# A change to a kernel

A Trainium2 kernel in raw Bass. Each change is traced through the code before it is run; then its result is given, and at the end why.

## The inputs

From the reference program:

~~~python
kernel_name = 'mk_conv_seq_d2_conv_nchw32_r4_f5168c'
~~~

The reference program's inputs, by name, type and shape:

~~~text
x: float32 [16, 32, 32, 32]
L0_conv_w1: float32 [32, 32, 3, 3]
L0_conv_b1: float32 [32]
L0_conv_w2: float32 [32, 64, 3, 3]
L0_conv_b2: float32 [32]
L0_conv_w3: float32 [32, 96, 3, 3]
L0_conv_b3: float32 [32]
L0_conv_w4: float32 [32, 128, 3, 3]
L0_conv_b4: float32 [32]
L0_conv_w5: float32 [32, 160, 3, 3]
L0_conv_b5: float32 [32]
L0_conv_w6: float32 [32, 160, 3, 3]
L0_conv_b6: float32 [32]
L0_conv_H: float32 [32, 32]
L1_conv_w1: float32 [192, 32, 1, 1]
L1_conv_w2: float32 [192, 1, 3, 3]
L1_conv_w3: float32 [32, 192, 1, 1]
~~~

## The kernel

This version passes the check below. Parts that the changes do not touch are left out, as marked.

~~~python
import numpy as np
import concourse.bass as bass
from concourse import mybir
from contextlib import ExitStack
F32 = mybir.dt.float32
F32R = mybir.dt.float32r
F16 = mybir.dt.float16
BF16 = mybir.dt.bfloat16
ALU = mybir.AluOpType
ACT = mybir.ActivationFunctionType
AX = mybir.AxisListType
B, C, S = 16, 32, 32
PX = S * S
NP = 128
PAIRS = B // 2
BATCH = 4
NB = B // BATCH
# ... lines 18 to 22 left out
MAGIC = 12582912.0
# ... lines 24 to 27 left out
ROWS = 8
RUN = 2 * S
PITCH = RUN + 8
DSZ = ROWS * PITCH
HALO = PITCH
OWN_T, OWN_T2, HALO_M2, HALO_P4 = 0, 32, 64, 96
PH = S // 2
# ... lines 35 to 44 left out
def by_rows(pixels):
    return pixels.rearrange("p (a l b) -> p a b l", l=S, b=2)
# ... lines 47 to 52 left out
def dense_block(nc, x_res, x_pads, x_mix, w_conv, bias, w_mix, h_cols, h_rows, b6, w_int, ident_in, keep):
    with ExitStack() as ctx:
        def sb(name, shape, dt=F32):
            return ctx.enter_context(nc.sbuf_tensor(name, shape, dt))
        def sem(name):
            return ctx.enter_context(nc.semaphore(name))
        NM = 6
        ALONE = (2, 5)
        w_raw = sb("w_raw", [NP, NM, 3 * NP])
        w_hl = sb("w_hl", [NP, 2, NM, 3, NP], F32R)
        mix_hl = sb("mix_hl", [NP, 2, MIX], F32R)
        mix4_hl = sb("mix4_hl", [96, MIX], F32R)
        hc = sb("hc", [NP, 3, S])
        hr = sb("hr", [96, S])
        bias_sb = sb("bias_sb", [NP, 4])
        b6_sb = sb("b6_sb", [NP, 1])
        ident, ones = keep.ident, keep.ones
        w2_sum = sb("w2_sum", [NP, NG])
        stat, top, top_d, inv = sb("stat", [NP, 3]), sb("top", [3, 1]), sb("top_d", [3, 3]), sb("inv", [NP, 3])
# ... lines 72 to 77 stand in the diff
        Y = sb("Y", [NP, 2, 8, MIX])
        mix_raw = Y[:, 0, 0:2]
        Zt = sb("Zt", [96, 2, PX])
        St = sb("St", [NP, 2, PX // 4])
        xb = [sb(f"xb{p}", [NP, 2, PX // 4]) for p in range(2)]
        sums_ps = ctx.enter_context(nc.psum_tensor("sums_ps", [NP, 4, HALF], F32))
        mix_ps = ctx.enter_context(nc.psum_tensor("mix_ps", [NP, 4, HALF], F32))
        w_in = [sem(f"w_in{n}") for n in range(NM)]
        mix_in, h_in, c_in = sem("mix_in"), sem("h_in"), sem("c_in")
        w_hi, w_ready = sem("w_hi"), sem("w_ready")
        zeroed, fields_zeroed, ones_set = sem("zeroed"), sem("fields_zeroed"), sem("ones_set")
        w_quantised = sem("w_quantised")
        x_in = [[sem(f"x_in{p}{u}") for u in range(2)] for p in range(2)]
        x_hi = [sem(f"x_hi{u}") for u in range(2)]
        x_split = [sem(f"x_split{u}") for u in range(2)]
        x_used = [sem(f"x_used{u}") for u in range(2)]
        f0_in, f_in, f_hi, f_lo, x4_hi, x4_lo, x4_copied = [[sem(f"{n}{u}") for u in range(2)] for n in (
            "f0_in", "f_in", "f_hi", "f_lo", "x4_hi", "x4_lo", "x4_copied")]
        halo_in = {f: [sem(f"halo_in{f}{u}") for u in range(2)] for f in range(1, 4)}
# ... lines 97 to 102 stand in the diff
        y_done, y_out = sem("y_done"), sem("y_out")
        s1_begun, s1_done, zt_done = sem("s1_begun"), sem("s1_done"), sem("zt_done")
        s3_done, st_done, sum_done = sem("s3_done"), sem("st_done"), sem("sum_done")
        xb_in = [sem(f"xb_in{p}") for p in range(2)]
        mx_done = sem("mx_done")
        int_in, id_in, stat_ready, stat_turned = sem("int_in"), sem("id_in"), sem("stat_ready"), sem("stat_turned")
        top_ready, spread, chain = sem("top_ready"), sem("spread"), sem("chain")
        scales_ready = sem("scales_ready")
        def steps(eng, step):
            step(0, 0, -1)
            step(1, 1, 0)
            step(2, 0, 0)
            with eng.Fori(0, 2) as k:
                step(k * 2 + 3, 1, k + 1)
# ... lines 117 to 122 stand in the diff
            return conv_sums(s, u)[64:NP, (f - 1) // 2, :]
        def side_sums(s, u, f):
            if f == 4:
                return conv_sums(s, u)[:, 0, :]
            return sums_ps[:, 2 * u + 1, :] if is_first(s) else mix_ps[:, u, :]
        def banks(p, u):
            return sums_ps if not u and is_before_last(p) else mix_ps
        def is_first(s):
            return isinstance(s, int) and s == 0
        def has_finish(s):
            return not (isinstance(s, int) and s < 2)
        def is_second(s):
            return isinstance(s, int) and s == 1
        def is_last(s):
            return isinstance(s, int) and s == PAIRS
        def is_before_last(s):
            return isinstance(s, int) and s == PAIRS - 1
        def mixed(p, u):
            at = 0 if is_before_last(p) else PX // 4 * u
            return banks(p, u)[0:96, :, at:at + PX // 4] if is_before_last(p) else mix_ps[0:96, :, at:at + PX // 4]
        def no_next(s):
            return isinstance(s, int) and s >= PAIRS - 1
        block = ctx.enter_context(nc.Block())
        @block.sync
        def _(sp):
            def load_x(s, p):
                for u in range(2):
                    sp.dma_start(x_own[p][u][:].rearrange("c a n -> c (a n)"),
                                 x_pads[s * 2 + u]).then_inc(x_in[p][u], 16)
            def halos(s, f, u):
                sp.wait_ge(own_ready[u], s * 3 + f)
# ... lines 154 to 170 stand in the diff
            sp.dma_start(bias_sb[:], bias).then_inc(c_in, 16)
            for n in range(1, NM):
                sp.dma_start(w_raw[:, n, :], w_conv[:, n, :]).then_inc(w_in[n], 16)
            sp.dma_start(hc[:].rearrange("p d l -> p (d l)"), h_cols).then_inc(h_in, 16)
            sp.dma_start(hr[:], h_rows).then_inc(h_in, 16)
            sp.dma_start(mix_raw.rearrange("p k m -> p (k m)"), w_mix).then_inc(mix_in, 16)
            sp.dma_start(b6_sb[:], b6).then_inc(c_in, 16)
            sp.dma_start(ident[:], ident_in).then_inc(id_in, 16)
            def step(s, odd, batch):
                p = s - 1
                if is_last(s):
                    return
                if not no_next(s):
                    if not is_first(s):
                        for u in range(2):
                            sp.wait_ge(x_split[u], s)
                    load_x(s + 1, 1 - odd)
# ... lines 188 to 191 left out
                if is_first(s):
                    sp.wait_ge(w_ready, NM)
                    sp.dma_start(w_raw[:].rearrange("p n m -> p (n m)")[:, 0:W2], w_int).then_inc(int_in, 16)
# ... lines 195 to 202 left out
                sp.wait_ge(mx_done, p + GRANT)
                sp.dma_start(xb[odd][:].rearrange("p u n -> p (u n)"), x_res[s]).then_inc(xb_in[odd], 16)
            steps(sp, step)
        @block.gpsimd
        def _(pool):
            nc.gpsimd.memset(keep.magic[:], IN_BF16)
            nc.gpsimd.memset(keep.fields[:], 0.0).then_inc(fields_zeroed, 1)
            nc.gpsimd.memset(keep.minus_zero[:], -ZERO)
            nc.gpsimd.memset(keep.zero_pt[:], ZERO)
            nc.gpsimd.memset(keep.c2_most[:], 0.0)
            pool.wait_ge(w_quantised, 1)
            w_q = keep.w_q
            for g in range(NG):
                values = w_q[:, W3:WX].rearrange("p (g t) -> p g t", t=16)[:, g, :]
                nc.gpsimd.tensor_tensor(
                    out=keep.diag[:, g], in0=keep.blocks[:].unsqueeze(1).broadcast_to([NP, 16, C]),
                    in1=values.unsqueeze(2).broadcast_to([NP, 16, C]), op=ALU.mult)
            w3 = w_q[:, W1:W3].rearrange("p (g m) -> p g m", m=NP)
            for half in (0, 64):
                nc.gpsimd.tensor_copy(keep.w3_swap[:, :, half:half + 64], w3[:, :, 64 - half:NP - half])
# ... lines 223 to 251 stand in the diff
                if not is_first(s):
                    act.wait_ge(y_done, (s - 1) * 16 + 8 * (u + 1))
                nc.scalar.activation(F_hl[u][:, 0], F[u][:], ACT.Relu).then_inc(f_hi[u], 1)
            def high_4(s, u):
                act.wait_ge(added[u], s * 2 + 2)
                if not is_first(s):
# ... lines 258 to 269 stand in the diff
                n = p * 2 + u
                act.wait_ge(s1_done, p + GRANT)
                for g in groups:
                    act.wait_ge(y_done, n * 8 + g + 1)
                    nc.scalar.activation(Y[:, u, g], banks(p, u)[:, g % 4, 0:MIX], ACT.Copy).then_inc(y_out, 1)
            def high_x(s, odd, turn, us=(0, 1)):
                for u in us:
                    act.wait_ge(x_in[odd][u], turn * 16)
                    if not is_first(s):
                        act.wait_ge(x_used[u], s)
                    nc.scalar.activation(D[0][u][:, 0],
                                         x_own[odd][u][:], ACT.Copy)\
                        .then_inc(x_hi[u], 1)
            def high_w(n):
                act.wait_ge(w_in[n], 16)
                nc.scalar.activation(w_hl[:, 0, n].rearrange("p d m -> p (d m)"), w_raw[:, n, :],
                                     ACT.Copy).then_inc(w_hi, 1)
            def high_mix():
                act.wait_ge(mix_in, 16)
                nc.scalar.activation(mix_hl[:, 0], mix_raw[:, 0], ACT.Copy).then_inc(w_hi, 1)
                nc.scalar.activation(mix4_hl[:], mix_raw[0:96, 1], ACT.Copy).then_inc(w_hi, 1)
            high_x(0, 0, 1, (0,))
            high_w(0)
            high_x(0, 0, 1, (1,))
            high_w(1)
            high_w(2)
            act.wait_ge(c_in, 16)
            def step(s, odd, batch):
                p = s - 1
                if is_last(s):
                    take_mix(p, 0, range(4))
                    copy_4(1)
                    take_mix(p, 0, range(4, 8))
# ... lines 303 to 329 stand in the diff
                if not is_before_last(s):
                    copy_4(1)
            steps(act, step)
            act.wait_ge(sum_done, 2 * PAIRS - 2)
            for q in range(4):
                nc.scalar.activation(fields_phase(keep, NB - 1, 0, q), values_phase(keep, NB - 1, 0, q), ACT.Copy)
        @block.vector
# ... lines 337 to 360 stand in the diff
                add_second(s, f, u)
            def low_x(s, odd, u):
                dve.wait_ge(x_hi[u], s + 1)
                nc.vector.tensor_tensor(
                    out=D[0][u][:, 1], in0=x_own[odd][u][:],
                    in1=D[0][u][:, 0].bitcast(F32), op=ALU.subtract).then_inc(x_split[u], 1)
            def low_f(s, u):
                dve.wait_ge(f_hi[u], s + 1)
                nc.vector.scalar_tensor_tensor(out=F_hl[u][:, 1], in0=F[u][:], scalar=0.0,
                                               in1=F_hl[u][:, 0].bitcast(F32), op0=ALU.max,
                                               op1=ALU.subtract).then_inc(f_lo[u], 1)
            def low_4(s, u):
                dve.wait_ge(x4_hi[u], s + 1)
# ... lines 374 to 380 stand in the diff
                n = p * 2 + u
                dve.wait_ge(s1_done, p + (1 + GRANT + (u if is_before_last(p) else 0)))
                dve.wait_ge(s3_done, n + (GRANT - 1))
                nc.vector.transpose(
                    Zt[:, u, :].rearrange("p (o l) -> p o l", l=S),
                    mixed(p, u).rearrange("p j (g o) -> p o g j", o=C)).then_inc(zt_done, 1)
            def turn_back(p, u):
                dve.wait_ge(s3_done, p * 2 + u + (1 + GRANT))
                nc.vector.transpose(
                    St[:, u].rearrange("p (l i) -> p l i", i=C),
                    banks(p, u)[:, 2 + u, 0:PX // 4].rearrange("p (o l) -> p l o", o=C)).then_inc(st_done, 1)
            def add_up(p, u, odd, batch):
                m, pair = 2 * (1 - odd) + u, 1 - odd
                if u == 0:
                    dve.wait_ge(c_in, 32)
                    dve.wait_ge(xb_in[pair], (batch + 1) * 16)
# ... lines 397 to 399 left out
                for pi in range(2):
                    for a in range(2):
                        k = slice(64 * a, 64 * a + 64)
                        last = nc.vector.scalar_tensor_tensor(
                            out=keep.values[64 * pi:64 * pi + 64, batch, m, PH // 2 * a:PH // 2 * (a + 1), :],
                            in0=st[k, pi], scalar=b6_sb[k], in1=xt[k, pi], op0=ALU.add, op1=ALU.add)
                last.then_inc(sum_done, 1)
# ... lines 407 to 419 left out
            done = [0]
            def link(ins):
                done[0] += 1
                ins.then_inc(chain, 1)
                dve.wait_ge(chain, done[0])
# ... lines 425 to 442 left out
            def quantise_weights():
                w = w_raw[:].rearrange("p n m -> p (n m)")
                for n, (a, b) in enumerate(((0, W1), (W3, W2), (W1, W3))):
                    last = nc.vector.tensor_scalar(w[:, a:b], w[:, a:b], inv[:, n:n + 1], MAGIC,
                                                   ALU.mult, ALU.add)
                link(last)
                link(nc.vector.tensor_scalar(keep.w_q[:], w[:, 0:W2], MAGIC, None, ALU.subtract))
                w_q = keep.w_q
                link(nc.vector.tensor_reduce(w2_sum[:], w_q[:, WX:W2].rearrange("p (g t) -> p g t", t=9),
                                             AX.X, ALU.add))
                nc.vector.tensor_scalar(keep.w2_bias[:], w2_sum[:], -ZERO, None, ALU.mult)
                with nc.allow_low_precision("sums of at most 42, exact in bfloat16"):
                    nc.vector.tensor_reduce(keep.w3_sum[:], w_q[:, W1:W3].rearrange("p (g m) -> p m g", m=NP),
                                            AX.X, ALU.add)
                for q in range(4):
                    last = nc.vector.tensor_copy(keep.blocks[32 * q:32 * q + 32],
                                                 ident[32 * q:32 * q + 32, 32 * q:32 * q + 32])
                last.then_inc(w_quantised, 1)
            def clear_pads(f):
                for u in range(2):
                    d = D[f][u][:].bitcast(F32)
                    flat = d.rearrange("p h a n -> p h (a n)")
                    nc.vector.memset(d[0:64, :, :, 0:4], 0.0)
                    nc.vector.memset(d[0:64, :, :, PITCH - 4:PITCH], 0.0)
                    nc.vector.memset(flat[HALO_M2:HALO_M2 + 32, :, 0:HALO], 0.0)
# ... lines 468 to 477 stand in the diff
            nc.vector.memset(ones[:], 1.0).then_inc(ones_set, 1)
            clear_pads(1)
            low_w(0)
            low_x(0, 0, 0)
            low_x(0, 0, 1)
            low_w(1)
            low_w(2)
            clear_pads(2)
            clear_pads(3)
            dve.wait_ge(zeroed, 6)
            def low_mix():
                dve.wait_ge(w_hi, NM + 2)
                nc.vector.tensor_tensor(out=mix_hl[:, 1], in0=mix_raw[:, 0], in1=mix_hl[:, 0].bitcast(F32),
                                        op=ALU.subtract).then_inc(w_ready, 1)
                nc.vector.tensor_tensor(out=mix4_hl[64:96], in0=mix_raw[64:96, 1],
                                        in1=mix4_hl[64:96].bitcast(F32), op=ALU.subtract).then_inc(w_ready, 1)
            def step(s, odd, batch):
                p = s - 1
                before = 1 - odd, batch - odd
                if is_last(s):
                    turn_s1(p - 1, 1)
                    turn_back(p - 1, 0)
                    turn_back(p - 1, 1)
                    add_up(p - 1, 0, *before)
                    add_up(p - 1, 1, *before)
                    turn_s1(p, 0)
                    largest(p - 1, *before)
                    turn_back(p, 0)
                    add_up(p, 0, odd, batch)
                    largest_last(0)
                    turn_s1(p, 1)
                    turn_back(p, 1)
                    add_up(p, 1, odd, batch)
                    largest_last(1)
# ... lines 512 to 518 stand in the diff
                    for n in range(3, NM):
                        low_w(n)
# ... lines 521 to 529 stand in the diff
                if not no_next(s):
                    low_x(s + 1, 1 - odd, 0)
                    low_x(s + 1, 1 - odd, 1)
                if has_finish(s):
                    add_up(p - 1, 0, *before)
                if is_first(s):
                    weight_peaks()
                split(s, 3, 0)
                split(s, 3, 1)
                if is_first(s):
                    top_weights()
                if is_second(s):
                    quantise_weights()
                    dve.wait_ge(fields_zeroed, 1)
                if has_finish(s):
                    add_up(p - 1, 1, *before)
                    largest(p - 1, *before)
                    into_fields(*before)
                low_f(s, 0)
                low_f(s, 1)
                if is_first(s):
                    weight_scales()
# ... lines 552 to 558 stand in the diff
        @block.tensor
        def _(pe):
            pe.sem_inc(s3_done, GRANT)
            pe.sem_inc(s1_done, GRANT)
            def conv(s, u, f, n, bank, start):
                for d in range(3):
                    for h, (wp, xp) in enumerate(((0, 0), (0, 1), (1, 0))):
                        last = nc.tensor.matmul(conv_sums(s, u)[:, bank, :], w_hl[:, wp, n, d, :],
                                                D[f][u][:, xp, :, 4 * d:4 * d + RUN],
                                                start=start and d == 0 and h == 0,
                                                stop=d == 2 and h == 2, skip_group_check=True)
                return last
            def weights(s, n):
                if is_first(s):
                    pe.wait_ge(w_ready, n)
            def turn_peaks():
                pe.wait_ge(id_in, 16)
                pe.wait_ge(stat_ready, 1)
                pe.wait_ge(added[0], 1)
                nc.tensor.transpose(sums_ps[0:3, 1, 0:NP], stat[:], ident[:]).then_inc(stat_turned, 1)
            def spread_weights():
                pe.wait_ge(top_ready, 1)
                pe.wait_ge(added[1], 1)
                nc.tensor.matmul(sums_ps[:, 3, HALF - 3:HALF], ones[0:3, :], top_d[:], start=True, stop=True)\
                    .then_inc(spread, 1)
            def transform_ready():
                pe.wait_ge(h_in, 32)
                pe.wait_ge(w_ready, NM + 2)
            def conv0(s, u):
                pe.wait_ge(x_split[u], s + 1)
                if not is_first(s) and not is_second(s):
                    pe.wait_ge(added[u], s * 2)
                weights(s, 1)
                conv(s, u, 0, 0, 0, True).then_inc(conv0_done[u], 1)
            def conv0_on(s, u):
                weights(s, 2)
# ... lines 595 to 608 stand in the diff
                if not is_first(s):
                    pe.wait_ge(y_out, (s - 1) * 16 + (5 + u))
                conv_alone(s, u, 2, 2)
            def conv1(s, u):
                weights(s, 4)
                conv(s, u, 1, 3, 1, False)
            def conv2(s, u):
                pe.wait_ge(halo_in[2][u], (s + 1) * 32)
                weights(s, 5)
                conv(s, u, 2, 4, 1, False).then_inc(conv_done[u], 1)
            def conv3(s, u):
                pe.wait_ge(halo_in[3][u], (s + 1) * 32)
                conv_alone(s, u, 4, 5)
            def mix_ready(p, u):
                pe.wait_ge(f_lo[u], p + 1)
                if banks(p, u) is not sums_ps:
                    for done in (zt_done, st_done) if u else (zt_done,):
                        pe.wait_ge(done, p * 2 + GRANT)
            def mix_x4_ready(p, u):
                pe.wait_ge(x4_lo[u], p + 1)
                pe.wait_ge(x4_copied[u], p + 1)
            def mix_rows(p, u, g):
                h, k = g // 4, slice(NP * (g % 4), NP * (g % 4) + NP)
                if g >= 4:
                    pe.wait_ge(y_out, (p * 2 + u) * 8 + (g - 3))
                elif banks(p, u) is sums_ps and g % 2 == 0:
                    pe.wait_ge(added[g // 2], 2 * PAIRS)
                y = banks(p, u)[:, g % 4, 0:MIX]
                for n, (wp, xp) in enumerate(((0, 0), (0, 1), (1, 0))):
                    nc.tensor.matmul(y, F_hl[u][:, xp, h, k], mix_hl[:, wp],
                                     start=n == 0, stop=False, skip_group_check=True)
            def mix_x4(p, u, g):
                nc.tensor.matmul(banks(p, u)[:, g % 4, 0:MIX], X4[u][:, g // 4, NP * (g % 4):NP * (g % 4) + NP],
                                 mix4_hl[:], start=False, stop=True, skip_group_check=True).then_inc(y_done, 1)
# ... lines 643 to 648 left out
            def stage1(p, *us):
# ... lines 650 to 652 left out
                for d in range(3):
                    for j in range(4):
                        k = slice(32 * j, 32 * j + 32)
                        for dy in range(3):
                            at = 96 * d + 32 * dy
                            y = Y[k, us[0]:us[-1] + 1, :, at:at + 32].rearrange("k u g o -> k (u g) o")
                            last = nc.tensor.matmul(out[32 * dy:32 * dy + 32, j, 0:PX // 4 * len(us)], hc[k, d], y,
                                                    start=d == 0, stop=d == 2, skip_group_check=True)
                last.then_inc(s1_done, 1)
            def stage3(p, u):
                pe.wait_ge(zt_done, p * 2 + (u + 1 + GRANT))
                zt = Zt[:, u, :].rearrange("p (o q l) -> p q o l", q=4, o=C)
                for q in range(4):
                    last = nc.tensor.matmul(banks(p, u)[32 * q:32 * q + 32, 2 + u, 0:PX // 4], hr[:], zt[:, q],
                                            start=True, stop=True, skip_group_check=True)
                last.then_inc(s3_done, 1)
            def step(s, odd, batch):
                p = s - 1
                dct = not is_first(s)
# ... lines 672 to 698 left out
                if is_first(s):
# ... lines 700 to 705 left out
                else:
                    if is_second(s):
# ... lines 708 to 711 left out
                        for u in range(2):
                            pe.wait_ge(added[u], 2)
# ... lines 714 to 729 left out
                if is_first(s):
# ... lines 731 to 744 left out
def quantised_block(nc, out, keep):
# ... lines 746 to 748 left out
    with ExitStack() as ctx:
        def sb(name, shape, dt=F32):
            return ctx.enter_context(nc.sbuf_tensor("q_" + name, shape, dt))
        def sem(name):
            return ctx.enter_context(nc.semaphore("q_" + name))
# ... lines 754 to 760 left out
        I = sb("I", [NP, NG, NB, SLOT], F16)
# ... lines 762 to 768 left out
        ps = ctx.enter_context(nc.psum_tensor("ps", [NP, 8, HALF], F32))
# ... lines 770 to 787 left out
        def _(sp):
            for b in range(NB):
                for h in range(2):
                    sp.wait_ge(c3_out, 2 * b + h + 1)
                    at = slice(HALF * h, HALF * h + HALF)
                    sp.dma_start(out[b, :, at], res[:, b % 2, at]).then_inc(stored[b % 2][h], 16)
            for n in range(2):
                for h in range(2):
                    sp.wait_ge(stored[n][h], 16 * NB // 2)
        @block.scalar
        def _(act):
            act.sem_inc(c1_out, GRANT)
            act.sem_inc(c2_out, GRANT)
            for q in range(4):
                last = nc.scalar.activation(fields_phase(keep, NB - 1, 2, q), values_phase(keep, NB - 1, 2, q),
                                            ACT.Copy)
            last.then_inc(fields_ready, 1)
            act.wait_ge(fields_ready, 1)
            act.wait_ge(scale_ready, 1)
            nc.scalar.activation(xq[:, NB - 1, :], fields[:, NB - 1], ACT.Identity,
                                 bias=keep.magic[:], scale=sc[:, 0, 3:4]).then_inc(xq_act, 1)
            act.wait_ge(w1_bias_ready, 1)
            with act.Fori(0, NG // 2) as k:
                for j in C1_ACT:
                    act.wait_ge(c1_done, k * C1_TILES + (j + 1))
                    if j in C1_OFFSET:
                        nc.scalar.activation(c1_tile(by_two, k, j), c1_slot(ps, j), ACT.Relu).then_inc(c1_out, 1)
                    else:
                        nc.scalar.activation(c1_tile(by_two, k, j), c1_slot(ps, j), ACT.Relu,
                                             bias=w1_bias[:, bass.ts(k * 2 + c1_group(j), 1)]).then_inc(c1_out, 1)
            act.wait_ge(scale_ready, 2)
            with act.Fori(0, NG) as g:
                for b in range(NB):
                    act.wait_ge(c2_done, g * NB + (b + 1))
                    nc.scalar.activation(I[:, g, b, 0:PX], ps[:, 2 * b:2 * b + 2].rearrange("p k n -> p (k n)"),
                                         ACT.Relu, bias=keep.w2_bias[:, bass.ts(g, 1)]).then_inc(c2_out, 1)
            act.wait_ge(scale_ready, 3)
            for b in range(NB):
                mine = slice(5 if b == 0 else 4, NG)
                nc.scalar.activation(Iq[:, mine, b, 0:PX], I[:, mine, b, 0:PX], ACT.Identity, bias=zero_pt[:],
                                     scale=sc[:, 2, 3:4]).then_inc(q3_act, 1)
        @block.vector
        def _(dve):
# ... lines 831 to 833 left out
            done = [0]
            def link(ins):
                done[0] += 1
                ins.then_inc(chain, 1)
                dve.wait_ge(chain, done[0])
# ... lines 839 to 931 left out
            def add_result(b):
                for h in range(2):
# ... lines 934 to 936 left out
                    at = slice(HALF * h, HALF * h + HALF)
# ... lines 938 to 941 left out
            for b in range(NB):
                mine = slice(0, 5 if b == 0 else 4)
# ... lines 944 to 949 left out
        def _(pe):
# ... lines 951 to 958 left out
            def keep_busy(count, bank=5):
                for _ in range(count):
                    nc.tensor.matmul(ps[:, bank], w_q[:, 0:NP], w_q[:, 0:HALF], start=True, stop=True)
            def sum_w1():
                for g in range(NG):
                    last = nc.tensor.matmul(ps[:, 5, g:g + 1], w_q[:, NP * g:NP * g + NP], minus_zero[:, 0:1],
                                            start=True, stop=True)
                last.then_inc(w1_summed, 1)
            spread_stat(0, between=sum_w1)
            pe.wait_ge(w1_bias_ready, 1)
            with pe.Fori(0, NG // 2) as k:
                for j in range(C1_TILES):
# ... lines 971 to 978 left out
                    for h in range(2):
# ... lines 980 to 983 left out
                        last = nc.tensor.matmul(c1_slot(ps, j)[:, h], w_q[:, bass.ts(k * 2 + par, NP)],
                                                x_low[:, at:at + CUT],
                                                start=j not in C1_OFFSET, stop=True)
                    last.then_inc(c1_done, 1)
# ... lines 988 to 1001 left out
            def c2_pair(g, two):
# ... lines 1003 to 1006 left out
                for n, quarter in enumerate(zip(*(c2_tile(row, col) for row in range(2) for col in range(2)))):
                    if n in C2_TURNS:
                        pe.wait_ge(c2_half, sets * 8 + C2_TURNS[n])
                    for row, col, b, h, pi, u, v, first, final in quarter:
                        rows = slice(64 * row, 64 * row + 64)
# ... lines 1012 to 1014 left out
                        last = nc.tensor.matmul(
# ... lines 1016 to 1018 left out
                            stop=final and row != b, skip_group_check=True)
                        if final and row == b:
                            last.then_inc(c2_half, 1)
                last.then_inc(c2_done, 2)
# ... lines 1023 to 1025 left out
            def zero_points(*banks):
                for bank in banks:
                    nc.tensor.matmul(ps[:, bank], keep.w3_sum[:], minus_zero[:], start=True, stop=False,
                                     skip_group_check=True)
# ... lines 1030 to 1044 left out
            for b in range(NB):
                pe.wait_ge(q3_ready, b + 1)
                pe.wait_ge(q3_act, b + 1)
                for h in range(2):
                    bank = ps[:, 2 * b + h]
                    for g in range(NG):
                        w3 = w3_swap[:, g] if b % 2 else w_q[:, W1 + NP * g:W1 + NP * g + NP]
                        last = nc.tensor.matmul(bank, w3,
                                                Iq[:, g, b, HALF * h:HALF * h + HALF], start=False,
                                                stop=g == NG - 1, skip_group_check=True)
                    last.then_inc(c3_done, 1)
# ... lines 1056 to 1076 left out
def program(nc, x_res, x_pads, x_mix, w_conv, bias, w_mix, h_cols, h_rows, b6, w_int, ident, out):
    keep = Kept()
    with ExitStack() as ctx:
        def sb(name, shape, dt=F32):
            return ctx.enter_context(nc.sbuf_tensor(name, shape, dt))
        keep.fields = sb("fields", [NP, NB, SLOT])
        keep.values = sb("values", [NP, NB, BATCH, PH, PH])
        keep.mx = sb("mx", [NP, PAIRS + 1])
        keep.ident, keep.ones = sb("ident", [NP, NP]), sb("ones", [NP, NP])
        keep.magic = sb("magic", [NP, 1])
        keep.blocks = sb("blocks", [NP, C], BF16)
        keep.minus_zero, keep.zero_pt = sb("minus_zero", [NP, HALF], BF16), sb("zero_pt", [NP, 1])
        keep.c2_most = sb("c2_most", [NP, 2, PX], F16)
        keep.w3_swap = sb("w3_swap", [NP, NG, NP], BF16)
        keep.diag = sb("diag", [NP, NG, 16, C], BF16)
        keep.w2_bias = sb("w2_bias", [NP, NG])
        keep.w3_sum = sb("w3_sum", [NP, NP], BF16)
        keep.w_scale = sb("w_scale", [NP, 3])
        keep.w_q = sb("w_q", [NP, W2], BF16)
        dense_block(nc, x_res, x_pads, x_mix, w_conv, bias, w_mix, h_cols, h_rows, b6, w_int, ident, keep)
# ... lines 1097 to 1103 stand in the diff
            if conv:
                w = f[f"L0_conv_w{conv}"][:, C * feature:C * feature + C]
                for q, u in enumerate((0, 1, -1, 2)):
                    for j in range(2):
                        if 0 <= u - j + 1 <= 2:
                            w_conv[q, :, n, :, h, j, :] = w[:, :, u - j + 1, :].transpose(1, 2, 0)
    x_pads = np.zeros((B, 4, C, ROWS, 2, S + 4), np.float32)
    for q, u in enumerate((0, 2, -2, 4)):
        for a, b in np.ndindex(8, 2):
            if 0 <= 4 * a + b + u < S:
                x_pads[:, q, :, a, b, 2:2 + S] = f["x"][:, :, 4 * a + b + u]
    x_pads = x_pads.transpose(0, 1, 2, 3, 5, 4)
    bias = np.stack([np.tile(f[f"L0_conv_b{n}"], 4) for n in range(1, 5)], 1)
    w6 = f["L0_conv_w6"].transpose(1, 3, 2, 0).reshape(5, C, MIX)
    w_mix = np.zeros((NP, 2, MIX), np.float32)
    w_mix[:, 0] = w6[0:4].reshape(NP, MIX)
    w_mix[0:96, 1] = np.tile(w6[4], (3, 1))
    x_mix = f["x"].reshape(B, C, 8, 2, 2, S).transpose(0, 1, 3, 2, 4, 5)
    H = f["L0_conv_H"]
    order = np.arange(S).reshape(2, PH // 2, 2).transpose(0, 2, 1).reshape(S)
    h_cols = np.zeros((4, S, 3, S), np.float32)
    h_rows = np.zeros((3, S, S), np.float32)
    for d in range(3):
        lo, hi = max(0, 1 - d), min(S, S + 1 - d)
        h_rows[d, :, lo:hi] = H.T[:, lo + d - 1:hi + d - 1]
    h_cols[:] = h_rows.transpose(1, 0, 2)[:, :, order]
    j = np.arange(S).reshape(8, 2, 2).transpose(1, 0, 2).reshape(S)
    h_rows = h_rows[:, j].reshape(3, S, PH, 2).transpose(0, 1, 3, 2)
# ... lines 1132 to 1147 left out
    return {
        "x_res": x_res.reshape(PAIRS, NP, 2 * PX // 4), "x_pads": x_pads.reshape(B, NP, DSZ), "w_conv": w_conv.reshape(NP, 6, 3 * NP), "bias": bias,
        "x_mix": x_mix.reshape(B, C, PX), "w_mix": w_mix.reshape(NP, 2 * MIX), "h_cols": h_cols.reshape(NP, 3 * S), "h_rows": h_rows.reshape(96, S),
# ... lines 1151 to 1153 left out
def kernel(**inputs):
# ... lines 1155 to 1165 left out
    return np.ascontiguousarray(got.transpose(0, 4, 3, 6, 1, 5, 2)).reshape(B, C, S, S)
~~~

## The check

Each version is built for the chip and then run in the instruction-level simulator with its race detector on. The run must end, and the outputs must be finite and agree with the reference within bounds. A version can fail by a data race, a semaphore race, a deadlock, NaN or inf, wrong values, a read of memory that it has not written, or a refusal by the build. The simulator fills memory that was never written with NaN and refuses most reads of bytes that still belong to an earlier tile.

## Change 1, to the kernel above

~~~diff
--- before.py
+++ after.py
@@ -72,6 +72,7 @@
         x_own = [[sb(f"x_own{p}{u}", [NP, ROWS, PITCH]) for u in range(2)] for p in range(2)]
         D = [[sb(f"D{f}{u}", [NP, 2, ROWS, PITCH], F32R) for u in range(2)] for f in range(4)]
         r = [sb(f"r{u}", [64, 8, 2, S]) for u in range(2)]
+        part = [sb(f"part{u}", [64, 8, 2, S]) for u in range(2)]
         F = [sb(f"F{u}", [NP, 2, HALF]) for u in range(2)]
         F_hl = [sb(f"F_hl{u}", [NP, 2, 2, HALF], F32R) for u in range(2)]
         X4 = [sb(f"X4{u}", [96, 2, HALF], F32R) for u in range(2)]
@@ -97,6 +98,7 @@
         conv0_done, conv_done = [[sem(f"{n}{u}") for u in range(2)] for n in ("conv0_done", "conv_done")]
         relu_done = [sem(f"relu_done{u}") for u in range(2)]
         hi_done = sem("hi_done")
+        high2_done = [sem(f"high2_done{u}") for u in range(2)]
         part_out, part_added, added = [[sem(f"{n}{u}") for u in range(2)]
                                        for n in ("part_out", "part_added", "added")]
         own_ready = [sem(f"own_ready{u}") for u in range(2)]
@@ -117,6 +119,8 @@
                 step(k * 2 + 4, 0, k + 1)
             step(7, 1, 3)
             step(8, 0, 3)
+        def own(f, u, h):
+            return D[f][u][0:64, h, :, 4:4 + RUN].rearrange("p a (l b) -> p a b l", b=2)
         def conv_sums(s, u):
             return (mix_ps if is_first(s) else sums_ps)[:, 2 * u:2 * u + 2]
         def own_sum(s, u, f):
@@ -154,17 +158,22 @@
                 flat = D[f][u][:].bitcast(F32).rearrange("p h a n -> p h (a n)")
                 sp.dma_start(flat[HALO_M2:HALO_M2 + 32, :, HALO:DSZ],
                              flat[OWN_T2:OWN_T2 + 32, :, 0:DSZ - HALO]).then_inc(halo_in[f][u], 16)
-                sp.dma_start(flat[HALO_P4:HALO_P4 + 32, :, 0:DSZ - HALO],
-                             flat[OWN_T:OWN_T + 32, :, HALO:DSZ]).then_inc(halo_in[f][u], 16)
+                if (f, u) != (2, 0):
+                    sp.dma_start(flat[HALO_P4:HALO_P4 + 32, :, 0:DSZ - HALO],
+                                 flat[OWN_T:OWN_T + 32, :, HALO:DSZ]).then_inc(halo_in[f][u], 16)
             def gather_x(s, u):
                 if not is_first(s):
                     sp.wait_ge(f_lo[u], s)
                 sp.dma_start(F[u][0:32].rearrange("p h n -> p (h n)"), x_mix[s * 2 + u]).then_inc(f0_in[u], 16)
             def gather(s, f, u):
-                sp.wait_ge(relu_done[u], s * 3 + f)
+                if f == 2:
+                    sp.wait_ge(added[u], s * 2 + 1)
+                else:
+                    sp.wait_ge(relu_done[u], s * 2 + (f + 1) // 2)
+                done = part[u] if f == 2 else r[u]
                 for h in range(2):
                     sp.dma_start(F[u][32 * f:32 * f + 32, h],
-                                 r[u][32 * h:32 * h + 32].rearrange("p a b l -> p (a b l)")).then_inc(f_in[u], 16)
+                                 done[32 * h:32 * h + 32].rearrange("p a b l -> p (a b l)")).then_inc(f_in[u], 16)
             sp.dma_start(x_own[0][0][:].rearrange("c a n -> c (a n)"), x_pads[0]).then_inc(x_in[0][0], 16)
             sp.dma_start(w_raw[:, 0, :], w_conv[:, 0, :]).then_inc(w_in[0], 16)
             sp.dma_start(x_own[0][1][:].rearrange("c a n -> c (a n)"), x_pads[1]).then_inc(x_in[0][1], 16)
@@ -223,29 +232,37 @@
         @block.scalar
         def _(act):
             def relu(s, f, u):
-                bank = (f - 1) // 2
-                if f == 2:
-                    act.wait_ge(added[u], s * 2 + 1)
-                    nc.scalar.activation(r[u][:], r[u][:], ACT.Relu).then_inc(relu_done[u], 1)
-                    return
                 if f == 1:
                     act.wait_ge(conv0_done[u], s + 1)
+                    if not is_first(s):
+                        act.wait_ge(own_ready[u], s * 3)
+                        act.wait_ge(f_in[u], s * 96)
                 else:
-                    act.wait_ge(conv_done[u], s * 5 + 3)
-                if f == 3:
+                    act.wait_ge(conv_done[u], s * 3 + 2)
+                    act.wait_ge(own_ready[u], s * 3 + 1)
+                    act.wait_ge(f_in[u], s * 96 + 32)
+                nc.scalar.activation(r[u][:], by_rows(conv_sums(s, u)[0:64, (f - 1) // 2, :]),
+                                     ACT.Relu, bias=bias_sb[0:64, f - 1:f]).then_inc(relu_done[u], 1)
+            def take_part(s, f, u):
+                if f == 2:
+                    act.wait_ge(conv0_done[u], s + 1)
+                    if not is_first(s):
+                        act.wait_ge(x4_lo[u], s)
+                        act.wait_ge(x4_copied[u], s)
+                else:
+                    act.wait_ge(conv_done[u], s * 3 + 2)
                     act.wait_ge(own_ready[u], s * 3 + 2)
                     act.wait_ge(f_in[u], s * 96 + 64)
-                elif not is_first(s):
-                    act.wait_ge(x4_lo[u], s)
-                    act.wait_ge(x4_copied[u], s)
-                nc.scalar.activation(r[u][:], by_rows(conv_sums(s, u)[0:64, bank, :]),
-                                     ACT.Relu, bias=bias_sb[0:64, f - 1:f]).then_inc(relu_done[u], 1)
-            def take_part(s, f, u):
-                act.wait_ge(conv_done[u], s * 5 + (1 if f == 2 else 4))
-                act.wait_ge(own_ready[u], s * 3 + f - 1)
-                act.wait_ge(f_in[u], s * 96 + 32 * (f - 1))
-                nc.scalar.activation(r[u][:], by_rows(own_sum(s, u, f)),
+                nc.scalar.activation(part[u][:], by_rows(own_sum(s, u, f)),
                                      ACT.Identity, bias=bias_sb[64:NP, f - 1:f]).then_inc(part_out[u], 1)
+            def high_2(s, u):
+                act.wait_ge(added[u], s * 2 + 1)
+                nc.scalar.activation(own(2, u, 0), part[u][:], ACT.Relu).then_inc(high2_done[u], 1)
+            def halo_2(s):
+                act.wait_ge(own_ready[0], s * 3 + 2)
+                flat = D[2][0][:].bitcast(F32).rearrange("p h a n -> p h (a n)")
+                act.dma_start(flat[HALO_P4:HALO_P4 + 32, :, 0:DSZ - HALO],
+                              flat[OWN_T:OWN_T + 32, :, HALO:DSZ]).then_inc(halo_in[2][0], 16)
             def high_f(s, u):
                 act.wait_ge(f0_in[u], s * 16 + 16)
                 act.wait_ge(f_in[u], s * 96 + 96)
@@ -258,12 +275,12 @@
                     act.wait_ge(y_done, (s - 1) * 16 + 8 * (u + 1))
                 for h in range(2):
                     k = slice(32 * h, 32 * h + 32)
-                    last = nc.scalar.activation(X4[u][k, h], r[u][k].rearrange("p a b l -> p (a b l)"), ACT.Relu)
+                    last = nc.scalar.activation(X4[u][k, h], part[u][k].rearrange("p a b l -> p (a b l)"), ACT.Relu)
                 last.then_inc(x4_hi[u], 1)
             def copy_4(u):
                 for h in range(2):
                     k = slice(32 * h, 32 * h + 32)
-                    last = nc.scalar.activation(X4[u][64:96, h], r[u][k].rearrange("p a b l -> p (a b l)"),
+                    last = nc.scalar.activation(X4[u][64:96, h], part[u][k].rearrange("p a b l -> p (a b l)"),
                                                 ACT.Relu)
                 last.then_inc(x4_copied[u], 1)
             def take_mix(p, u, groups=range(8)):
@@ -303,27 +320,28 @@
                     take_mix(p, 1)
                     return
                 relu(s, 1, 0)
+                take_part(s, 2, 0)
                 relu(s, 1, 1)
+                take_part(s, 2, 1)
                 if is_first(s):
                     for n in range(3, NM):
                         high_w(n)
                     high_mix()
                 else:
                     take_mix(p, 0)
-                take_part(s, 2, 0)
-                take_part(s, 2, 1)
-                relu(s, 2, 0)
-                relu(s, 2, 1)
+                high_2(s, 0)
+                halo_2(s)
+                high_2(s, 1)
                 if not no_next(s):
                     high_x(s + 1, 1 - odd, batch + 2)
                 relu(s, 3, 0)
+                take_part(s, 4, 0)
                 relu(s, 3, 1)
                 if not is_first(s):
                     take_mix(p, 1)
+                take_part(s, 4, 1)
                 high_f(s, 0)
                 high_f(s, 1)
-                take_part(s, 4, 0)
-                take_part(s, 4, 1)
                 high_4(s, 0)
                 copy_4(0)
                 high_4(s, 1)
@@ -337,24 +355,29 @@
         def _(dve):
             for free in (zt_done, st_done, mx_done):
                 dve.sem_inc(free, GRANT)
-            def own(f, u, h):
-                return D[f][u][0:64, h, :, 4:4 + RUN].rearrange("p a (l b) -> p a b l", b=2)
             def split(s, f, u):
                 src = r[u][:]
-                dve.wait_ge(relu_done[u], s * 3 + f)
+                dve.wait_ge(relu_done[u], s * 2 + (f + 1) // 2)
                 high = own(f, u, 0)
                 nc.vector.tensor_copy(high, src).then_inc(hi_done, 1)
-                dve.wait_ge(hi_done, s * 6 + 2 * (f - 1) + u + 1)
+                dve.wait_ge(hi_done, s * 4 + f + u)
                 nc.vector.tensor_tensor(out=own(f, u, 1), in0=src, in1=high.bitcast(F32),
                                         op=ALU.subtract).then_inc(own_ready[u], 1)
+            def split_2(s, u):
+                dve.wait_ge(high2_done[u], s + 1)
+                for b in range(2):
+                    last = nc.vector.scalar_tensor_tensor(
+                        out=own(2, u, 1)[:, :, b, :], in0=part[u][:, :, b, :], scalar=0.0,
+                        in1=own(2, u, 0)[:, :, b, :].bitcast(F32), op0=ALU.max, op1=ALU.subtract)
+                last.then_inc(own_ready[u], 1)
             def add_first(s, f, u):
                 dve.wait_ge(part_out[u], s * 2 + f // 2)
-                dve.wait_ge(conv_done[u], s * 5 + (2 if f == 2 else 5))
-                nc.vector.tensor_tensor(out=r[u][:], in0=by_rows(side_sums(s, u, f))[64:NP], in1=r[u][:],
+                dve.wait_ge(conv_done[u], s * 3 + (1 if f == 2 else 3))
+                nc.vector.tensor_tensor(out=part[u][:], in0=by_rows(side_sums(s, u, f))[64:NP], in1=part[u][:],
                                         op=ALU.add).then_inc(part_added[u], 1)
             def add_second(s, f, u):
                 dve.wait_ge(part_added[u], s * 2 + f // 2)
-                nc.vector.tensor_tensor(out=r[u][:], in0=by_rows(side_sums(s, u, f))[0:64], in1=r[u][:],
+                nc.vector.tensor_tensor(out=part[u][:], in0=by_rows(side_sums(s, u, f))[0:64], in1=part[u][:],
                                         op=ALU.add).then_inc(added[u], 1)
             def add_parts(s, f, u):
                 add_first(s, f, u)
@@ -374,7 +397,7 @@
                 for h in range(2):
                     k, low = slice(32 * h, 32 * h + 32), slice(32 - 32 * h, 64 - 32 * h)
                     last = nc.vector.scalar_tensor_tensor(
-                        out=X4[u][low, h], in0=r[u][k].rearrange("p a b l -> p (a b l)"), scalar=0.0,
+                        out=X4[u][low, h], in0=part[u][k].rearrange("p a b l -> p (a b l)"), scalar=0.0,
                         in1=X4[u][k, h].bitcast(F32), op0=ALU.max, op1=ALU.subtract)
                 last.then_inc(x4_lo[u], 1)
             def turn_s1(p, u):
@@ -468,10 +491,10 @@
                     nc.vector.memset(flat[HALO_P4:HALO_P4 + 32, :, DSZ - HALO:DSZ], 0.0).then_inc(zeroed, 1)
             def low_w(n):
                 dve.wait_ge(w_hi, n + 1)
-                cols = slice(0, 64 if n in ALONE else NP)
+                cols = slice(64 if n in ALONE else 0, NP)
                 if n in ALONE:
                     nc.vector.tensor_copy(w_hl[:, 1, n, :, 64:NP], w_hl[:, 0, n, :, 64:NP].bitcast(F32))
-                nc.vector.tensor_tensor(out=w_hl[:, 1, n, :, cols],
+                nc.vector.tensor_tensor(out=w_hl[:, 1, n, :, 0:64 if n in ALONE else NP],
                                         in0=w_raw[:, n, :].rearrange("p (d m) -> p d m", d=3)[:, :, cols],
                                         in1=w_hl[:, 0, n, :, cols].bitcast(F32),
                                         op=ALU.subtract).then_inc(w_ready, 1)
@@ -512,7 +535,6 @@
                     return
                 split(s, 1, 0)
                 if has_finish(s):
-                    turn_s1(p - 1, 0)
                     turn_s1(p - 1, 1)
                 split(s, 1, 1)
                 if is_first(s):
@@ -521,9 +543,9 @@
                     low_mix()
                 add_parts(s, 2, 0)
                 add_first(s, 2, 1)
-                split(s, 2, 0)
+                split_2(s, 0)
                 add_second(s, 2, 1)
-                split(s, 2, 1)
+                split_2(s, 1)
                 if has_finish(s):
                     turn_back(p - 1, 0)
                     turn_back(p - 1, 1)
@@ -552,7 +574,7 @@
                 add_parts(s, 4, 0)
                 add_parts(s, 4, 1)
                 low_4(s, 0)
-                if is_before_last(s):
+                if not is_first(s):
                     turn_s1(p, 0)
                 low_4(s, 1)
             steps(dve, step)
@@ -595,14 +617,11 @@
                 conv(s, u, 0, 1, 1, True).then_inc(x_used[u], 1)
             def conv_alone(s, u, f, n):
                 weights(s, n + 1)
-                bank, side = conv_sums(s, u)[:, (f - 1) // 2, :], side_sums(s, u, f)
                 for d in range(3):
-                    last = nc.tensor.matmul(bank, w_hl[:, 0, n, d, :], D[f - 1][u][:, 1, :, 4 * d:4 * d + RUN],
-                                            start=False, stop=d == 2, skip_group_check=True)
-                last.then_inc(conv_done[u], 1)
-                for d in range(3):
-                    last = nc.tensor.matmul(side, w_hl[:, 1, n, d, :], D[f - 1][u][:, 0, :, 4 * d:4 * d + RUN],
-                                            start=d == 0, stop=d == 2, skip_group_check=True)
+                    for w, x in ((0, 1), (1, 0)):
+                        last = nc.tensor.matmul(side_sums(s, u, f), w_hl[:, w, n, d, :],
+                                                D[f - 1][u][:, x, :, 4 * d:4 * d + RUN],
+                                                start=d == 0 and w == 0, stop=d == 2 and w == 1, skip_group_check=True)
                 last.then_inc(conv_done[u], 1)
             def conv1_alone(s, u):
                 pe.wait_ge(halo_in[1][u], (s + 1) * 32)
@@ -1097,7 +1116,7 @@
         quantised_block(nc, out, keep)
 def lay_out(a):
     f = {n: np.asarray(v) for n, v in a.items()}
-    groups = ((0, (1, 2)), (0, (3, 4)), (1, (2, 2)), (1, (3, 4)), (2, (3, 4)), (3, (4, 4)))
+    groups = ((0, (1, 2)), (0, (3, 4)), (1, (0, 2)), (1, (3, 4)), (2, (3, 4)), (3, (0, 4)))
     w_conv = np.zeros((4, C, len(groups), 3, 2, 2, C), np.float32)
     for n, (feature, convs) in enumerate(groups):
         for h, conv in enumerate(convs):
~~~

### Trace

1. The diff, in order.
- New SBUF `part[u]`, [64, 8, 2, 32] fp32, and semaphore `high2_done[u]`; `own` moves to the outer scope.
- `halos`: SP skips the P4 copy for (2, 0). `gather`: f == 2 waits `added` and reads `part`; f = 1, 3 wait `relu_done` at 2s + (f+1)//2.
- ACT: `relu` only for f = 1, 3; `take_part` writes `part`; new `high_2` and `halo_2`; `high_4` and `copy_4` read `part`; step order changes.
- DVE: `split` counts, new `split_2`, adds and `low_4` on `part`, `low_w` columns, `turn_s1(p, 0)` moved to the end of the previous step.
- PE: `conv_alone` puts both products in `side_sums`, one increment. Host: groups 2 and 5 become (0, 2) and (0, 4).

2. Space. `part` adds 2 × 2048 = 4096 bytes per partition. The printed tiles give about 147 KB in `dense_block` (`D` 36,864, `w_hl` 18,432, `Y` 18,432 with MIX = 288), and `keep` about 52.5 KB with NG = 6. That makes about 204 KB with `part`, against roughly 208 KiB. `SLOT` is left out, so no exact total is possible; nothing printed shows an overflow.

3. Does the algebra of `conv_alone` hold? In group (0, 2), columns 0:64 of the high weights are zero and 64:128 hold conv 2. `low_w` copies high weights to `w_hl[:, 1, n, :, 64:NP]` and writes the low part of columns 64:128 into columns 0:64. The (w=0, x=1) matmul gives high × x_low in rows 64:128. The (1, 0) matmul gives high × x_high in rows 64:128 and low × x_high in rows 0:64. The DVE adds both halves. All three products appear once, and `own_sum` supplies feature 0 plus bias. The same holds for f = 4, where `own_sum` supplies features 0, 1 and 2 plus bias. The group starts once (d == 0, w == 0) over a whole bank, so no other group's bits there matter. Values agree.

4. `conv_done` now rises by 3 a step: `conv_alone` f=2, `conv2`, `conv_alone` f=4. `add_first` f=2 waits 3s+1, `relu` f=3 and `take_part` f=4 wait 3s+2, and `add_first` f=4 waits 3s+3. At s = 0: 1, 2, 3; at s = 4: 13, 14, 15; at s = 7: 22, 23, 24. `hi_done` rises by 4: f+u gives 1, 2, 3, 4. `relu_done`: (1+1)//2 = 1, (3+1)//2 = 2. All match.

5. Can `take_part(s, 2, u)` read bank 0 so early? For the bank it waits only `conv0_done`. Formerly `conv_alone` still accumulated into that bank; now it writes `side_sums`. The next writer of conv bank 0 is conv3, which waits `halo_in[3]`, hence `split(s, 3)`, hence `relu(s, 3, u)`, which follows this `take_part` on ACT. Closed.

6. Side banks for s ≥ 1, f = 2 are `mix_ps[:, u]`. The DVE may now add before `take_mix(p, 0)` ends. PE waits `y_out` at 16(s−1)+5+u, so group 4+u is already out of bank u, and the remaining takes of `take_mix` use later banks. No bank meeting there.

7. Who may still be reading `part` when it is overwritten? For `take_part(s, 4)`: `own_ready` ≥ 3s+2 covers `split_2`, and through its wait for `high2_done` also `high_2`, and `f_in` ≥ 96s+64 stands for gather 2. For `take_part(s, 2)`: `x4_lo` ≥ s covers `low_4`, and `x4_copied` ≥ s covers `high_4`/`copy_4`.

8. Does `f_in` ≥ 96s+32 in `relu(s, 3, u)` still name gather 1? Gather 2 now waits `added`, not the reuse of `r`, and gather 3 can be in flight beside gather 2 at a 64 wait. The Trainium skill's DMA page says shared-semaphore counts can then be filled by a later DMA, with no FIFO completion. That is a real weakness on silicon. All of these come from the SP queue, however, and the passing kernel already waits `c_in` at 16 while the `b6` DMA, also on SP, can be in flight. That shape is therefore accepted by the check, unless it is timed differently here.

9. `r` reuse: `relu` f=3 waits `own_ready` 3s+1 (split 1 finished); `relu(s+1, 1)` waits 3(s+1) and `f_in` 96(s+1), all three gathers. Closed.

10. `halo_in[2][0]` now gets 16 from SP and 16 from ACT. `conv2` waits 32(s+1): at s = 0, 32 is reachable only by both. A step s+1 halo needs `own_ready` 3s+5, after `added` of step s+1, after PE passed the wait. No foreign increment can fill it. Sources and destinations differ in partitions (64:96 and 96:128), and pads were cleared on DVE before `own_ready`.

11. `high_2` writes `D[2][u]` high. `added` ≥ 2s+1 needs a PE matmul after `conv2(s−1, u)`, whose halo wait covered the old DMAs. `split_2` waits `high2_done` s+1 and increments `own_ready` after the second half. Its operands are legal SBUF views on partitions 0:64, three dims each. Gather 2 moves unclipped sums, but `high_f` applies Relu and `low_f` applies max 0.

12. Deadlock? DVE: `add_parts(2, 0)`, `add_first(2, 1)`, `split_2(0)`. ACT has both `take_part` f=2 before `take_mix`, then `high_2(0)`, `halo_2`, `high_2(1)`. `halo_2` needs `high_2(0)` and `part_out[1]`, both earlier. `take_part(4, 0)` before `relu(3, 1)` needs gather 2 of u=0, which the old `relu` f=3 already required before halos 3. No cycle.

13. `turn_s1(p, 0)` at the end of step s for s ≥ 1: order stays (p,0), then (p,1) in step s+1; s = 7 and 8 give (6,0), (6,1), (7,0), (7,1). It waits `s1_done` p+1+GRANT and `s3_done` 2p−1+GRANT, the latter stage3(p−1, 0), which `turn_back` in the same step already needs. Where PE issues stage1(p) is left out; the mix of p is evacuated by ACT in step s before `take_part(4, 1)`. PE's `zt_done` waits keep their counts. `turn_s1(p, 1)` keeps its place before `split(s+1, 1, 1)`, so its order against stage3 in bank 2 is unchanged.

14. Forecast. No certain fault appears. The riskiest new accesses are the rewrites of `r` and `part` under a partial `f_in` count, resting on one SP queue as `c_in` does, and the two-queue `halo_in[2][0]`, closed by the full 32(s+1) wait. Unseen PE order around stage1 leaves a smaller doubt. The version is expected to pass.

Verdict before the run: it passes the check (chance of passing: 73 in 100).

### Result

The version failed with a semaphore race.

~~~text
SemaphoreRace: SP (I-105) increments semaphore 128:f_in1 from 64 to 80 and is not ordered after Activation (I-494)'s wait for it >= 64, which can be met by SP (I-93) (incremented it to 48), SP (I-94) (incremented it to 64) and also by SP (I-94) (incremented it to 64) and this update: on hardware the wait may pass after either.
~~~

## Trying a fix

Step 8 found this: at s = 0, `take_part(s, 4, 1)` (I-494) waits for 64, counting gather 2 (I-93, I-94), while gather 3's 64-to-80 increment (I-105) needs only `relu(s, 3, 1)`, ahead of that wait. SP must order successive gathers.

~~~diff
--- before.py
+++ after.py
@@ -172,4 +172,6 @@
                     sp.wait_ge(relu_done[u], s * 2 + (f + 1) // 2)
                 done = part[u] if f == 2 else r[u]
+                if f > 1:
+                    sp.wait_ge(f_in[u], s * 96 + 32 * (f - 1))
                 for h in range(2):
                     sp.dma_start(F[u][32 * f:32 * f + 32, h],
~~~

Gather 2 is now issued after the count 96s+32 and gather 3 after 96s+64, so their increments follow those counted by both partial waits. The first gather of a step already follows the full 96s. SP waits only for its own earlier DMAs, likely issued in order 1, 2, 3, so no cycle should arise. No space or semaphore is added. A second hidden race, perhaps in the moved transpose, is the remaining risk. Chance of passing: 84 in 100.

The patched version passed the check.

The pass confirms the order between successive gathers, and with it the cure; the patched version was not run on a chip. "SP must order successive gathers" is too strong: separate counts, or earlier ACT waits, would also do. The calls of `gather` in the steps stand in left-out lines, so their order on SP cannot be read here; that the new waits close no cycle rests on the pass. The patch gives up the overlap of one tile's gathers and holds later SP work behind them.

## Why change 1 failed

The deciding rule is in the message and in the Trainium skill's DMA page: two DMAs in flight must not share a semaphore under a partial count that can be met by more than one set of their increments. Before the change, each partial wait stood on ACT ahead of the operation that released the next gather: the wait for gather 1 in `take_part` for f = 2, the wait for gather 2 in `relu` for f = 3. A chip can be harmed, because engines finish independently and ACT may overwrite `part[u]` while gather 2 still reads it.

The trace in hindsight. Step 8 cited the right rule, then dismissed it through `c_in`. It assumed that the acceptance of one pair of SP loads extends to this pair. At `c_in` ACT has already waited for `w_in[1]` and `w_in[2]`, loads that SP issued behind the bias load over all 16 engines, so the bias has landed by then.

Following gather 3 of u = 1 back to the `relu_done` increment in `relu(s, 3, 1)` that releases it, and seeing that nothing waited for by then shows gather 2 landed and that ACT waits for 96s+64 only afterwards, in `take_part(s, 4, 1)`, would have settled it.

Step 7's "`f_in` ≥ 96s+64 stands for gather 2" is false for the same reason, and step 14 repeats "resting on one SP queue", which does not order the completion of DMAs that are spread over several engines.

The message names neither the u = 0 wait at 64 nor the ones at 32; the patched version orders the gathers behind the counts of all of them.

To carry over. When a change moves a wait on a shared DMA semaphore, or the event that releases the next DMA on it, check that each partial-count wait, or another wait for the same count, still comes before the release of the next increment. Being issued from the same queue does not supply that order.
